# A change to a kernel

A Trainium2 kernel in raw Bass. Each change is traced through the code before it is run; then its result is given, and at the end why.

## The inputs

From the reference program:

~~~python
kernel_name = 'mk_flamingo_gated_d1_seqx_r4_828ff6'
~~~

The reference program's inputs, by name, type and shape:

~~~text
x: float32 [8, 256, 1024]
ctx_4096: float32 [8, 256, 1024]
g_xattn: float32 [1]
g_ffn: float32 [1]
L0_ffn_W: float32 [1024, 1024]
L0_ffn_b: float32 [1024]
L0_ffn_A: float32 [16, 16, 1024]
L0_ffn_B: float32 [16, 1024, 16]
L0_ffn_probs: float32 [16]
~~~

## The kernel

This version passes the check below. Parts that the changes do not touch are left out, as marked.

~~~python
from contextlib import ExitStack
import concourse.bass as bass
from concourse import mybir
F32 = mybir.dt.float32
F32R = mybir.dt.float32r
BF16 = mybir.dt.bfloat16
ALU = mybir.AluOpType
ACT = mybir.ActivationFunctionType
P = 128
BATCH, L, D = 8, 256, 1024
HALF = D // 2
UNITS = 2 * BATCH
TILES = HALF // P
KD = D // P
E, R = 16, 16
TOPK = 11
GONE = -3.0e38
EPS = 1e-5
FC, FS, NC, NS, IDENT = 0, P, 2 * P, 3 * P, 4 * P
MASK, NSIN = IDENT + P, IDENT + P + 1
CORR_C, CORR_S = NSIN + 1, NSIN + 1 + L
OUT = CORR_S + L
TABLE = OUT + 4 * L
T_FILLS = 6
XW_FILLS = 5
P1_STEPS = 4
P2_STEPS = 5
TOP_STEPS = 23
RS_STEPS = (5, 4)
FIX_STEPS = 4
RING = 4
PREPARED_PE = {(-1, "scores"): (0, 2), (-1, "end"): (2, 4), (0, "values"): (4, 8), (0, "scores"): (8, 10),
               (0, "end"): (10, 11), (1, "values"): (11, 16)}
PREPARED_ACT = {(-1, "scores"): (0, 2), (0, "softmax"): (2, 6), (0, "values"): (6, 7), (0, "scores"): (7, 9), (0, "end"): (9, 11),
                (1, "softmax"): (11, 16)}
PREPARED_DVE = {(-1, "end"): (0, 2), (0, "max"): (2, 3), (0, "replaced"): (3, 4), (0, "max again"): (4, 5),
# ... lines 37 to 39 left out
def live(v, n):
    return not isinstance(v, int) or 0 <= v < n
def some(v):
    return not isinstance(v, int) or v > 0
def most(v, n):
    return min(v, n) if isinstance(v, int) else v
def blocks(prepared, slot, place):
    return range(*prepared.get((slot, place), (0, 0))) if isinstance(slot, int) else ()
def apart(eng, turns):
    eng.sem_inc(turns, 1)
def build(nc, x, ctx_kv, v_last, g_attn, g_ffn, W, bias, A, B, probs, table, out):
    with ExitStack() as ctx:
        def sb(name, shape, dt=F32):
            return ctx.enter_context(nc.sbuf_tensor(name, shape, dt))
        def sem(name):
            return ctx.enter_context(nc.semaphore(name))
        tab = sb("tab", [P, TABLE])
        w_hi = sb("w_hi", [P, KD, D], F32R)
        w_lo = sb("w_lo", [P, KD, D], F32R)
        xr = sb("xr", [P, RING, 2, D])
        qh = sb("qh", [P, 2, HALF])
        vt = sb("vt", [P, 2, D])
        vl = sb("vl", [P, D])
        eq, oq, ev, ov = (sb(n, [P, HALF]) for n in ("eq", "oq", "ev", "ov"))
        Q = sb("Q", [P, 2, HALF])
        Q_cross = sb("Q_cross", [P, 2, HALF])
        V = sb("V", [P, 2, 4, HALF])
        Wsp = sb("Wsp", [P, 4, HALF])
        W_cross = sb("W_cross", [P, 4, HALF])
        wfold = sb("wfold", [P, 2, HALF])
        corr = sb("corr", [P, TILES, L])
        left = sb("left", [P, TILES, L])
        prob = sb("prob", [P, TILES, L])
        top = sb("top", [P, TILES, 16])
        top_rel = sb("top_rel", [P, TILES, TOPK])
# ... lines 75 to 86 left out
        g_in, g_t = sb("g_in", [P, 2]), sb("g_t", [P, 2])
        pr = sb("pr", [P, 2])
        t_ps, xw_ps, c_ps, fo_ps = (ctx.enter_context(nc.psum_tensor(n, [P, 2, 512], F32))
                                    for n in ("t_ps", "xw_ps", "c_ps", "fo_ps"))
        pB = xr[:, 3, :, :]
        A_sb = [xhat, gbias]
        spare = [xr[:, 2, :, :].rearrange("p r d -> p (r d)")
                 ] + [a[:, :, :].rearrange("p k n -> p (k n)") for a in (Wsp, W_cross)]
        W_rows = [spare[k // 2 % 3][:, k % 2 * D:(k % 2 + 1) * D] for k in range(KD)]
        ident = tab[:, IDENT:IDENT + P]
        mask = tab[:, MASK:MASK + 1]
        ld_tab, ld_x, ld_v, ld_vl, ld_g = (sem(n) for n in ("ld_tab", "ld_x", "ld_v", "ld_vl", "ld_g"))
        ld_B, ld_A, ld_probs, ld_bias = (sem(n) for n in ("ld_B", "ld_A", "ld_probs", "ld_bias"))
        ld_W = [sem(f"ld_W{k}") for k in range(KD)]
        ld_basis = sem("ld_basis")
        st_out = [sem("st_lo"), sem("st_hi")]
        g_ready, gbias_ready, basis_ready, consts_ready = (sem(n) for n in ("g_ready", "gbias_ready", "basis_ready",
                                                                           "consts_ready"))
        pB_done, prep_full, prep_sum, prep_hi, prep_lo = (sem(n) for n in ("pB_done", "prep_full", "prep_sum",
                                                                          "prep_hi", "prep_lo"))
        xw_full, xw_evac, t_full, t_evac = (sem(n) for n in ("xw_full", "xw_evac", "t_full", "t_evac"))
        ft_full, ft_hi, ft_lo, f_full, f_evac = (sem(n) for n in ("ft_full", "ft_hi", "ft_lo", "f_full", "f_evac"))
        o_full, x1_step, c_full, c_evac = (sem(n) for n in ("o_full", "x1_step", "c_full", "c_evac"))
        top_step, top_act, exp_done = (sem(n) for n in ("top_step", "top_act", "exp_done"))
        p1_step, p2_step, nyq1, nyq2, fix_step = (sem(n) for n in ("p1_step", "p2_step", "nyq1", "nyq2", "fix_step"))
# ... lines 112 to 117 left out
        def x_tile(b, r):
            return xr[:, b & (RING - 1), r, :]
        def x_half(b, r, h):
            return xr[:, b & (RING - 1), r, h * HALF:(h + 1) * HALF]
        def all_slots(eng, slot):
            for i in (-1, 0, 1):
                slot(i, 0)
                slot(i, 1)
            with eng.Fori(2, 7) as i:
                slot(i, 0)
                slot(i, 1)
            for i in (7, 8, 9):
                slot(i, 0)
                slot(i, 1)
        @block.sync
        def _(sp):
            sp.dma_start(xr[:, 0, :, :], x[0]).then_inc(ld_x, 16)
            sp.dma_start(tab[:, 0:CORR_C], table[:, 0:CORR_C]).then_inc(ld_tab, 16)
            sp.dma_start(vt[:, :, :], ctx_kv[0]).then_inc(ld_v, 16)
            sp.dma_start(g_in[:, 0:1], g_attn.partition_broadcast(P)).then_inc(ld_g, 16)
            sp.dma_start(g_in[:, 1:2], g_ffn.partition_broadcast(P)).then_inc(ld_g, 16)
            sp.dma_start(vl[:, :], v_last[0].partition_broadcast(P)).then_inc(ld_vl, 16)
            for q in range(2):
                sp.dma_start(pr[:, q:q + 1],
                             probs[q * 8:(q + 1) * 8].unsqueeze(1).broadcast_to((8, R)).unsqueeze(2)
                             ).then_inc(ld_probs, 16)
            sp.dma_start(pB, B.rearrange("(a p) o -> p a o", p=P)).then_inc(ld_B, 16)
            for q in range(2):
                sp.dma_start(A_sb[q][:, :], A.rearrange("e r d -> (e r) d")[q * P:(q + 1) * P]).then_inc(ld_A, 16)
            sp.dma_start(tab[:, CORR_C:TABLE], table[:, CORR_C:TABLE]).then_inc(ld_basis, 16)
            for k in range(6):
                sp.dma_start(W_rows[k], W[k * P:(k + 1) * P]).then_inc(ld_W[k], 16)
            sp.wait_ge(ld_x, 16)
            sp.dma_start(xr[:, 1, :, :], x[1]).then_inc(ld_x, 16)
            sp.wait_ge(kv_fold, 4)
            sp.wait_ge(ld_v, 16)
            sp.dma_start(vt[:, :, :], ctx_kv[1]).then_inc(ld_v, 16)
            for k in (6, 7):
                sp.wait_ge(prep_lo, 2 * (k - 5))
                sp.dma_start(W_rows[k], W[k * P:(k + 1) * P]).then_inc(ld_W[k], 16)
            def body(i):
                if live(i - 2, BATCH):
                    sp.wait_ge(f_evac, 2 * (i - 2) + 2)
                    apart(sp, sp_turns)
                    sp.dma_start(out[i - 2, 1], x_tile(i - 2, 1)).then_inc(st_out[1], 16)
                if live(i + 1, BATCH):
                    sp.wait_ge(fix_step, FIX_STEPS * (2 * i + 2))
                    sp.wait_ge(ld_vl, 16 * (i + 1))
                    sp.dma_start(vl[:, :], v_last[i + 1].partition_broadcast(P)).then_inc(ld_vl, 16)
                if live(i - 1, BATCH):
                    sp.wait_ge(f_evac, 2 * (i - 1) + 1)
                    apart(sp, sp_turns)
                    sp.dma_start(out[i - 1, 0], x_tile(i - 1, 0)).then_inc(st_out[0], 16)
                if live(i + 2, BATCH):
                    sp.wait_ge(kv_fold, 4 * (i + 2))
                    apart(sp, sp_turns)
                    sp.wait_ge(ld_v, 16 * (i + 2))
                    sp.dma_start(vt[:, :, :], ctx_kv[i + 2]).then_inc(ld_v, 16)
                    if not isinstance(i, int) or i >= 2:
                        for r in range(2):
                            sp.wait_ge(st_out[r], 16 * (i - 1))
                    else:
                        sp.wait_ge(prep_lo, 2 * KD)
                    sp.wait_ge(ld_x, 16 * (i + 2))
                    apart(sp, sp_turns)
                    sp.dma_start(xr[:, (i + 2) & (RING - 1), :, :], x[i + 2]).then_inc(ld_x, 16)
            body(0)
            sp.dma_start(gbias[:, :], bias.partition_broadcast(P)).then_inc(ld_bias, 16)
            body(1)
            with sp.Fori(2, 6) as i:
                body(i)
            for i in (6, 7, 8, 9):
                body(i)
            for r in range(2):
                sp.wait_ge(st_out[r], 16 * BATCH)
        @block.tensor
        def _(pe):
            mm = nc.tensor.matmul
            pe.wait_ge(ld_tab, 16)
            def prepare_weights(u, place):
                for n in blocks(PREPARED_PE, u, place):
                    k, q = n // 2, n % 2
                    cols = slice(q * HALF, (q + 1) * HALF)
                    if n == 0:
                        pe.wait_ge(ld_A, 32)
                        pe.wait_ge(pB_done, 2)
                    if n >= 2:
                        pe.wait_ge(prep_sum, n - 1)
                    for a in range(2):
                        last = mm(fo_ps[:, q, :], A_sb[a][:, k * P:(k + 1) * P], pB[:, a, cols],
                                  start=(a == 0), stop=(a == 1))
                    last.then_inc(prep_full, 1)
            def transform(v, fills):
                for k in fills:
                    c, src = ((FC, eq), (FS, oq), (FC, ev), (FS, ov), (NC, ov), (NS, ev))[k]
                    if k >= 2 or some(v):
                        pe.wait_ge(t_evac, T_FILLS * v + k - 1)
                    mm(t_ps[:, k % 2, :], tab[:, c:c + P], src[:, :], start=True, stop=True).then_inc(t_full, 1)
            def slot(i, s):
                u = 2 * i + s
                v = u - 1
                if live(v, UNITS):
# ... lines 220 to 222 left out
                    for f in range(2):
                        for t in range(TILES):
                            last = nc.tensor.transpose(xw_ps[:, f, t * P:(t + 1) * P],
                                                       prob[:, t, f * P:(f + 1) * P], ident)
                    last.then_inc(xw_full, 1)
                j = u - 3
                if live(u + 1, UNITS):
# ... lines 230 to 233 left out
                for f in range(2):
                    if live(v, UNITS):
                        for k, (c, fold) in list(enumerate(((FC, 0), (FS, 1), (NC, 1), (NS, 0))))[2 * f:2 * f + 2]:
                            pe.wait_ge(xw_evac, XW_FILLS * v + max(k, 1))
                            mm(xw_ps[:, k % 2, :], tab[:, c:c + P], wfold[:, fold, :],
                               start=True, stop=True).then_inc(xw_full, 1)
                    if live(j, UNITS):
                        if f == 0:
# ... lines 242 to 245 left out
                        for k in range(4):
                            last = nc.tensor.transpose(t_ps[:, f, k * P:(k + 1) * P],
                                                       xhat[:, (4 * f + k) * P:(4 * f + k + 1) * P], ident)
                        last.then_inc(ft_full, 1)
                if live(j, UNITS):
                    pe.wait_ge(x1_step, most(u - 1, UNITS))
# ... lines 252 to 261 left out
                    for q in range(2):
                        for k in range(KD):
                            last = mm(fo_ps[:, q, :], xT_lo[:, k, :], w_hi[:, k, q * HALF:(q + 1) * HALF],
                                      start=False, stop=(k == KD - 1))
                    last.then_inc(f_full, 1)
                prepare_weights(u, "values")
                v = u + 1
                if live(v, UNITS):
                    pe.wait_ge(kv_fold, 2 * (v + 1))
                    if live(j, UNITS):
                        pe.wait_ge(ft_lo, j + 1)
                    transform(v, (2, 3, 4, 5))
                v = u - 1
                if live(v, UNITS):
                    pe.wait_ge(p2_step, P2_STEPS * (v + 1))
                    pe.wait_ge(nyq2, v + 1)
                    if some(v):
                        pe.wait_ge(x1_step, v)
                    else:
                        pe.wait_ge(basis_ready, 1)
                        pe.wait_ge(prep_sum, 2 * KD)
                    if live(j, UNITS):
                        pe.wait_ge(f_evac, j + 1)
                    for r in range(2):
                        for k, spec in enumerate((Wsp[:, 0, :], W_cross[:, 0, :], Wsp[:, 2, :], W_cross[:, 2, :])):
                            c = OUT + k * L + r * P
                            last = mm(fo_ps[:, r, :], tab[:, c:c + P], spec, start=(k == 0), stop=(k == 3))
                    last.then_inc(o_full, 1)
                prepare_weights(u, "scores")
                v = u + 1
                if live(v, UNITS):
                    if isinstance(u, int) and u == -1:
                        pe.wait_ge(ld_basis, 16)
                    pe.wait_ge(p1_step, P1_STEPS * (v + 1))
                    pe.wait_ge(nyq1, v + 1)
                    if some(v):
                        pe.wait_ge(c_evac, 2 * v)
                    for n in range(2):
                        for t in (2 * n, 2 * n + 1):
                            ps = c_ps[:, n, (t % 2) * L:(t % 2 + 1) * L]
                            mm(ps, Q[:, 0, t * P:(t + 1) * P], tab[:, CORR_C:CORR_C + L], start=True, stop=False)
                            last = mm(ps, Q_cross[:, 0, t * P:(t + 1) * P], tab[:, CORR_S:CORR_S + L],
                                      start=False, stop=True)
                        last.then_inc(c_full, 1)
                prepare_weights(u, "end")
            all_slots(pe, slot)
        @block.scalar
        def _(act):
            def prepare_weights(u, place):
                for n in blocks(PREPARED_ACT, u, place):
                    k, q = n // 2, n % 2
                    cols = slice(q * HALF, (q + 1) * HALF)
                    act.wait_ge(prep_sum, n + 1)
                    nc.scalar.activation(w_hi[:, k, cols], W_rows[k][:, cols], ACT.Copy, scale=g_t[:, 1:2]
                                         ).then_inc(prep_hi, 1)
            def gates():
                act.wait_ge(ld_g, 32)
                nc.scalar.activation(g_t[:, :], g_in[:, :], ACT.Tanh).then_inc(g_ready, 1)
                act.preload_act_table_set("natural_log_exp_and_others")
            def gated_basis():
                act.wait_ge(g_ready, 1)
                act.wait_ge(ld_basis, 16)
                nc.scalar.activation(tab[:, OUT:OUT + 4 * L], tab[:, OUT:OUT + 4 * L], ACT.Copy,
                                     scale=g_t[:, 0:1]).then_inc(basis_ready, 1)
            def normalize(r, b, j):
                act.wait_ge(rs_step[1], RS_STEPS[1] * (b + 1))
                if some(j):
                    act.wait_ge(ft_full, 2 * j)
                apart(act, act_turns)
                nc.scalar.activation(xhat[:, :], x_tile(b, r), ACT.Identity, bias=shift[1][:, r:r + 1],
                                     scale=rstd[1][:, r:r + 1]).then_inc(xhat_done, 1)
            def copy_spectra(v, fills, h):
                for k in fills:
                    act.wait_ge(t_full, T_FILLS * v + k + 1)
                    if k == 0 and some(v):
                        act.wait_ge(c_full, 2 * v)
                    if k == 2 and some(v - 1):
                        act.wait_ge(p2_step, P2_STEPS * (v - 2) + 2)
                    dst = Q[:, k, :] if k < 2 else V[:, h, k - 2, :]
                    nc.scalar.activation(dst, t_ps[:, k % 2, :], ACT.Copy).then_inc(t_evac, 1)
            def next_rows(i):
                scrap = qh[:, :, :].bitcast(BF16)
                act.wait_ge(ld_x, 16 * (i + 2))
                if some(i + 1):
                    act.wait_ge(q_fold, 4 * (i + 1))
                    act.wait_ge(rs_step[0], RS_STEPS[0] * (i + 1))
                apart(act, act_turns)
                for r in range(2):
                    nc.scalar.activation(scrap[:, r, :], x_tile(i + 1, r), ACT.Identity,
                                         accum_out=row_sum[:, r:r + 1]).then_inc(sum_done, 1)
                act.wait_ge(rs_step[0], RS_STEPS[0] * (i + 1) + 1)
                apart(act, act_turns)
                for r in range(2):
                    nc.scalar.activation(scrap[:, r, :], x_tile(i + 1, r), ACT.Square,
                                         bias=minus_mean[:, r:r + 1],
                                         accum_out=row_sq[:, r:r + 1]).then_inc(sq_done, 1)
            def slot(i, s):
                u = 2 * i + s
                if isinstance(u, int) and u == -1:
                    gates()
                v = u - 1
                if live(v, UNITS):
                    act.wait_ge(xw_full, XW_FILLS * v + 1)
                    nc.scalar.activation(wfold[:, :, :], xw_ps[:, :, :], ACT.Copy).then_inc(xw_evac, 1)
                if s == 1 and live(i - 1, BATCH):
                    normalize(0, i - 1, 2 * (i - 1))
                if live(u + 1, UNITS):
                    copy_spectra(u + 1, (0, 1), 1 - s)
                def copy_weight_spectra(fills):
                    for k in fills:
                        act.wait_ge(xw_full, XW_FILLS * v + k + 2)
                        if k == 0 and some(v):
                            act.wait_ge(o_full, v)
                        elif k == 0:
                            act.wait_ge(prep_lo, 8)
                        nc.scalar.activation(Wsp[:, k, :], xw_ps[:, k % 2, :], ACT.Copy).then_inc(xw_evac, 1)
                j = u - 3
                for f in range(2):
                    if live(v, UNITS):
                        copy_weight_spectra((2 * f, 2 * f + 1))
                    if live(j, UNITS):
                        act.wait_ge(ft_full, 2 * j + f + 1)
                        nc.scalar.activation(xT_hi[:, 4 * f:4 * f + 4, :],
                                             t_ps[:, f, :].rearrange("p (k n) -> p k n", k=4),
                                             ACT.Copy).then_inc(ft_hi, 1)
                prepare_weights(u, "softmax")
                if live(u, UNITS):
                    act.wait_ge(top_step, TOP_STEPS * u + 13)
                    nc.scalar.activation(top_exp[:, :, :], top_rel[:, :, :], ACT.Exp).then_inc(top_act, 1)
                    act.wait_ge(top_step, TOP_STEPS * u + 19)
                    nc.scalar.activation(log_sum[:, :], top_sum[:, :], ACT.Ln).then_inc(top_act, 1)
                    act.wait_ge(top_step, TOP_STEPS * u + 20)
                    for t in range(TILES):
                        nc.scalar.activation(prob[:, t, :], corr[:, t, :], ACT.Exp,
                                             bias=exp_bias[:, t:t + 1]).then_inc(exp_done, 1)
                early = not live(j, UNITS) and u != -2
                if s == 0 and live(i + 1, BATCH) and not early:
                    next_rows(i)
                prepare_weights(u, "values")
                v = u + 1
                if live(v, UNITS):
                    copy_spectra(v, (2, 3, 4, 5), 1 - s)
                if s == 0 and live(i + 1, BATCH) and early:
                    next_rows(i)
                if isinstance(u, int) and u == -1:
                    gated_basis()
                w = u + 2
                if live(w, UNITS):
                    act.wait_ge(rs_step[0], RS_STEPS[0] * (i + 2))
                    if some(w):
                        act.wait_ge(q_fold, 2 * w)
                    apart(act, act_turns)
                    for r in range(2):
                        nc.scalar.activation(qh[:, r, :], x_half(i + 1, r, s), ACT.Identity,
                                             bias=shift[0][:, r:r + 1],
                                             scale=rstd[0][:, r:r + 1]).then_inc(qhat_done, 1)
                prepare_weights(u, "scores")
                v = u + 1
                if live(v, UNITS):
                    for n in range(2):
                        act.wait_ge(c_full, 2 * v + n + 1)
                        nc.scalar.activation(corr[:, 2 * n:2 * n + 2, :],
                                             c_ps[:, n, :].rearrange("p (t l) -> p t l", t=2),
                                             ACT.Copy).then_inc(c_evac, 1)
                prepare_weights(u, "end")
                if s == 1 and live(i - 1, BATCH):
# ... lines 428 to 430 left out
        def _(dve):
            tt = nc.vector.tensor_tensor
            stt = nc.vector.scalar_tensor_tensor
            def expert_weights():
                dve.wait_ge(ld_probs, 32)
                dve.wait_ge(ld_B, 16)
                for a in range(2):
                    tt(pB[:, a, :], pB[:, a, :], pr[:, a:a + 1].broadcast_to((P, D)), ALU.mult
                       ).then_inc(pB_done, 1)
            def prepare_weights(u, place):
                for n in blocks(PREPARED_DVE, u, place):
                    k, q = n // 2, n % 2
                    rows = W_rows[k][:, q * HALF:(q + 1) * HALF]
                    dve.wait_ge(ld_W[k], 16)
                    dve.wait_ge(prep_full, n + 1)
                    tt(rows, fo_ps[:, q, :], rows, ALU.add).then_inc(prep_sum, 1)
                    for m in ([n - 1] if n >= 1 else []) + ([n] if n == 2 * KD - 1 else []):
                        k, q = m // 2, m % 2
                        cols = slice(q * HALF, (q + 1) * HALF)
                        dve.wait_ge(prep_hi, m + 1)
                        stt(out=w_lo[:, k, cols], in0=W_rows[k][:, cols], scalar=g_t[:, 1:2],
                            in1=w_hi[:, k, cols].bitcast(F32), op0=ALU.mult, op1=ALU.subtract).then_inc(prep_lo, 1)
            def layer_stats(b, h):
                if h == 0 and some(b):
# ... lines 455 to 465 left out
            def slot(i, s):
# ... lines 467 to 508 left out
                    def pairs(a):
                        return a.rearrange("p (g c) n -> p g c n", g=2)
# ... lines 511 to 522 left out
                if live(v, UNITS):
                    dve.wait_ge(p2_step, p2 + 1)
                    tt(Wsp[:, :, :], V[:, h, :, :], Wsp[:, :, :], ALU.mult).then_inc(p2_step, 1)
                    tt(W_cross[:, 0::2, :], W_cross[:, 0::2, :], W_cross[:, 1::2, :], ALU.subtract
                       ).then_inc(p2_step, 1)
                    dve.wait_ge(p2_step, p2 + 2)
                    stt(out=Wsp[:, 0, :], in0=Wsp[:, 1, :], scalar=mask, in1=Wsp[:, 0, :], op0=ALU.mult,
                        op1=ALU.add).then_inc(p2_step, 1)
                    tt(Wsp[:, 2, :], Wsp[:, 2, :], Wsp[:, 3, :], ALU.add).then_inc(p2_step, 1)
                if live(u, UNITS):
                    dve.wait_ge(exp_done, TILES * (u + 1))
                    stt(out=left[:, :, :], in0=left[:, :, :], scalar=0.95 * GONE, in1=prob[:, :, :],
                        op0=ALU.is_le, op1=ALU.mult).then_inc(top_step, 1)
                    dve.wait_ge(top_step, base + 21)
                    for f, op in enumerate((ALU.add, ALU.subtract)):
# ... lines 538 to 547 left out
                if live(v, UNITS):
                    p1 = P1_STEPS * v
                    K = V[:, h, 0:2, :]
                    if isinstance(u, int) and u == -1:
                        dve.wait_ge(ld_tab, 16)
                    dve.wait_ge(t_evac, T_FILLS * v + 4)
                    if some(v):
                        dve.wait_ge(c_full, 2 * v)
                    tt(Q_cross[:, :, :], Q[:, :, :], K[:, ::-1, :], ALU.mult).then_inc(p1_step, 1)
                    dve.wait_ge(p1_step, p1 + 1)
                    tt(Q[:, :, :], Q[:, :, :], K, ALU.mult).then_inc(p1_step, 1)
                    tt(Q_cross[:, 0, :], Q_cross[:, 0, :], Q_cross[:, 1, :], ALU.subtract).then_inc(p1_step, 1)
                    dve.wait_ge(p1_step, p1 + 2)
                    stt(out=Q[:, 0, :], in0=Q[:, 1, :], scalar=mask, in1=Q[:, 0, :], op0=ALU.mult, op1=ALU.add
                        ).then_inc(p1_step, 1)
                prepare_weights(u, "scores")
                w = u + 2
                if live(w, UNITS):
                    if some(w):
                        dve.wait_ge(t_full, T_FILLS * w)
                    dve.wait_ge(ld_v, 16 * (i + 2))
                    kv = [vt[:, r, s * HALF:(s + 1) * HALF] for r in range(2)]
                    tt(ev[:, :], kv[0], kv[1], ALU.add).then_inc(kv_fold, 1)
                    tt(ov[:, :], kv[0], kv[1], ALU.subtract).then_inc(kv_fold, 1)
                if isinstance(u, int) and u == -2:
                    expert_weights()
                prepare_weights(u, "end")
                v = u - 1
                if live(v, UNITS):
                    b = i - 1 if s == 0 else i
                    dve.wait_ge(o_full, v + 1)
                    rows = xr[:, b & (RING - 1), :, h * HALF:(h + 1) * HALF]
                    tt(rows, rows, fo_ps[:, :, :], ALU.add).then_inc(x1_step, 1)
                    dve.wait_ge(x1_step, v + 1)
                    layer_stats(b, h)
            all_slots(dve, slot)
        @block.gpsimd
        def _(pool):
            ptt = nc.gpsimd.tensor_tensor
            for c, value in enumerate((-0.5, EPS, -1.0, float(L), 1.0 / D, -1.0 / D, 1.0)):
                nc.gpsimd.memset(consts[:, c, :], value).then_inc(consts_ready, 1)
            pool.wait_ge(consts_ready, 7)
            one_row = consts[0:1, 6, 0:1].broadcast_to((1, HALF))
            minus_half, eps, minus_one, steps, one_dth, minus_dth = (consts[:, c, :] for c in range(6))
            def query_scales(b):
                step, done = rs_step[0], RS_STEPS[0] * b
                pool.wait_ge(sum_done, 2 * (b + 1))
                ptt(minus_mean[:, :], row_sum[:, :], minus_dth, ALU.mult).then_inc(step, 1)
                pool.wait_ge(sq_done, 2 * (b + 1))
                ptt(var_eps[0][:, :], row_sq[:, :], one_dth, ALU.mult).then_inc(step, 1)
                pool.wait_ge(step, done + 2)
                ptt(var_eps[0][:, :], var_eps[0][:, :], eps, ALU.add).then_inc(step, 1)
                pool.wait_ge(step, done + 3)
                ptt(rstd[0][:, :], var_eps[0][:, :], minus_half, ALU.pow).then_inc(step, 1)
                pool.wait_ge(step, done + 4)
                ptt(shift[0][:, :], minus_mean[:, :], rstd[0][:, :], ALU.mult).then_inc(step, 1)
            def row_scales(b):
                step, done = rs_step[1], RS_STEPS[1] * b
                pool.wait_ge(mv_done, 2 * (b + 1))
                ptt(var_eps[1][:, :], mv[:, :, 1], eps, ALU.add).then_inc(step, 1)
                pool.wait_ge(step, done + 1)
                ptt(rstd[1][:, :], var_eps[1][:, :], minus_half, ALU.pow).then_inc(step, 1)
                pool.wait_ge(step, done + 2)
                ptt(shift[1][:, :], mv[:, :, 0], rstd[1][:, :], ALU.mult).then_inc(step, 1)
                pool.wait_ge(step, done + 3)
                ptt(shift[1][:, :], shift[1][:, :], minus_one, ALU.mult).then_inc(step, 1)
            def gated_bias(b, r, j):
                pool.wait_ge(xhat_done, j + 1)
                ptt(x_tile(b, r), x_tile(b, r), gbias[:, :], ALU.add).then_inc(gb_added, 1)
            def slot(i, s):
                u = 2 * i + s
                if s == 1 and live(i - 1, BATCH):
                    if isinstance(i, int) and i == 1:
                        pool.wait_ge(ld_bias, 16)
                        pool.wait_ge(g_ready, 1)
                        ptt(gbias[:, :], gbias[:, :], g_t[:, 1:2].broadcast_to((P, D)), ALU.mult
                            ).then_inc(gbias_ready, 1)
                        pool.wait_ge(gbias_ready, 1)
                    gated_bias(i - 1, 0, 2 * (i - 1))
                v = u - 1
                if live(v, UNITS):
                    pool.wait_ge(p2_step, P2_STEPS * (v + 1))
                    ptt(W_cross[0:1, 0, :], Wsp[0:1, 1, :], one_row, ALU.mult).then_inc(nyq2, 1)
                if s == 0 and live(i + 1, BATCH):
                    if some(i + 1):
                        pool.wait_ge(qhat_done, 4 * (i + 1))
                    query_scales(i + 1)
                v = u + 1
                if live(v, UNITS):
                    pool.wait_ge(p1_step, P1_STEPS * (v + 1))
                    ptt(Q_cross[0:1, 0, :], Q[0:1, 1, :], one_row, ALU.mult).then_inc(nyq1, 1)
                w = u + 2
                if live(w, UNITS):
                    if some(w):
                        pool.wait_ge(t_full, T_FILLS * (w - 1) + 2)
                    pool.wait_ge(qhat_done, 2 * (w + 1))
                    ptt(eq[:, :], qh[:, 0, :], qh[:, 1, :], ALU.add).then_inc(q_fold, 1)
                    ptt(oq[:, :], qh[:, 0, :], qh[:, 1, :], ALU.subtract).then_inc(q_fold, 1)
                if s == 0 and live(i - 1, BATCH):
                    if some(i - 1):
                        pool.wait_ge(xhat_done, 2 * (i - 1))
                    row_scales(i - 1)
                v = u + 1
                if live(v, UNITS):
                    h = 1 - s
                    b = i if s == 0 else i + 1
                    cols = slice(h * HALF, (h + 1) * HALF)
                    fix = FIX_STEPS * v
                    pool.wait_ge(ld_vl, 16 * (b + 1))
                    ptt(vl[0:1, cols], vl[0:1, cols], steps[0:1, 0:1].broadcast_to((1, HALF)), ALU.mult
                        ).then_inc(fix_step, 1)
                    pool.wait_ge(fix_step, fix + 1)
                    ptt(V[0:1, h, 0, :], V[0:1, h, 0, :], vl[0:1, cols], ALU.add).then_inc(fix_step, 1)
                    pool.wait_ge(fix_step, fix + 2)
                    ptt(vl[:, cols], vl[:, cols], tab[:, NSIN:NSIN + 1].broadcast_to((P, HALF)), ALU.mult
                        ).then_inc(fix_step, 1)
                    pool.wait_ge(fix_step, fix + 3)
                    pool.wait_ge(t_evac, T_FILLS * (v + 1))
                    ptt(V[:, h, 3, :], V[:, h, 3, :], vl[:, cols], ALU.add).then_inc(fix_step, 1)
                if s == 1 and live(i - 1, BATCH):
                    gated_bias(i - 1, 1, 2 * (i - 1) + 1)
            all_slots(pool, slot)
def constants():
    import numpy as np
    f = np.arange(P)
    n = f + 0.5
    sine_f = f.copy()
    sine_f[0] = P
    odd = (2 * f + 1) * np.pi / L
    t = np.arange(L)
    rows = np.concatenate([t[:P], t[:P - 1:-1]])
    cos, sin = 2 * np.cos(2 * np.pi * np.outer(f, t) / L), -2 * np.sin(2 * np.pi * np.outer(f, t) / L)
    cos[0], sin[0] = 1.0, (-1.0) ** t
    scale = 1.0 / L
    parts = [
        np.cos(2 * np.pi * np.outer(n, f) / L), np.sin(2 * np.pi * np.outer(n, sine_f) / L),
        np.cos(np.outer(n, odd)), np.sin(np.outer(n, odd)),
        np.eye(P), (f > 0)[:, None], (-1.0 / np.sin(odd / 2) / np.where(f == 0, L, 1))[:, None],
        cos * scale, sin * scale,
        cos[:, rows] * scale / 2, sin[:, rows] * scale / 2,
        np.cos(np.outer(odd, rows)) * scale, -np.sin(np.outer(odd, rows)) * scale,
    ]
    return np.ascontiguousarray(np.concatenate(parts, axis=1).astype(np.float32))
def kernel(**inputs):
    import numpy as np
    import concourse.bacc as bacc
    from concourse.bass_utils import run_bass_kernel_spmd
    def paired(a):
        return np.ascontiguousarray(np.stack([a[:, :P], a[:, :P - 1:-1]], axis=2))
    data = {k: np.asarray(v) for k, v in inputs.items()}
    arrays = {
        "x": paired(data["x"]), "ctx": paired(data["ctx_4096"]),
        "v_last": np.ascontiguousarray(data["ctx_4096"][:, L - 1, :]),
        "g_xattn": data["g_xattn"], "g_ffn": data["g_ffn"], "W": data["L0_ffn_W"].T, "b": data["L0_ffn_b"],
        "A": data["L0_ffn_A"],
        "B": data["L0_ffn_B"].transpose(0, 2, 1).reshape(E * R, D), "probs": data["L0_ffn_probs"], "table": constants(),
    }
    arrays = {f"in_{k}": np.ascontiguousarray(v) for k, v in arrays.items()}
    nc = bacc.Bacc("TRN2", target_bir_lowering=False, num_devices=1)
    args = [nc.dram_tensor(k, v.shape, mybir.dt.from_np(v.dtype), kind="ExternalInput").ap()
            for k, v in arrays.items()]
    out = nc.dram_tensor("out", (BATCH, 2, P, D), F32, kind="ExternalOutput").ap()
    build(nc, *args, out)
    r = run_bass_kernel_spmd(nc, [arrays], core_ids=[0])
    got = r.results[0]["out"]
    return np.concatenate([got[:, 0], got[:, 1, ::-1]], axis=1)
~~~

## The check

Each version is built for the chip and then run in the instruction-level simulator with its race detector on. The run must end, and the outputs must be finite and agree with the reference within bounds. A version can fail by a data race, a semaphore race, a deadlock, NaN or inf, wrong values, a read of memory that it has not written, or a refusal by the build. The simulator fills memory that was never written with NaN and refuses most reads of bytes that still belong to an earlier tile.

## Change 1, to the kernel above

~~~diff
--- before.py
+++ after.py
@@ -18,9 +18,9 @@
 EPS = 1e-5
 FC, FS, NC, NS, IDENT = 0, P, 2 * P, 3 * P, 4 * P
 MASK, NSIN = IDENT + P, IDENT + P + 1
-CORR_C, CORR_S = NSIN + 1, NSIN + 1 + L
-OUT = CORR_S + L
-TABLE = OUT + 4 * L
+TABLE = NSIN + 1
+CORR, OUT = 0, 2 * L
+INVERSE = OUT + 4 * L
 T_FILLS = 6
 XW_FILLS = 5
 P1_STEPS = 4
@@ -47,13 +47,18 @@
     return range(*prepared.get((slot, place), (0, 0))) if isinstance(slot, int) else ()
 def apart(eng, turns):
     eng.sem_inc(turns, 1)
-def build(nc, x, ctx_kv, v_last, g_attn, g_ffn, W, bias, A, B, probs, table, out):
+def build(nc, x, ctx_kv, v_last, g_attn, g_ffn, W, bias, A, B, probs, table, inverse, out):
     with ExitStack() as ctx:
         def sb(name, shape, dt=F32):
             return ctx.enter_context(nc.sbuf_tensor(name, shape, dt))
         def sem(name):
             return ctx.enter_context(nc.semaphore(name))
+        def whole_and_split(name, shape):
+            with nc.sbuf_tensor(name, shape, F32) as whole:
+                pass
+            return whole, sb(f"{name}_r", shape, F32R)
         tab = sb("tab", [P, TABLE])
+        inv_hi, inv_lo = sb("inv_hi", [P, INVERSE], F32R), sb("inv_lo", [P, INVERSE], F32R)
         w_hi = sb("w_hi", [P, KD, D], F32R)
         w_lo = sb("w_lo", [P, KD, D], F32R)
         xr = sb("xr", [P, RING, 2, D])
@@ -61,11 +66,11 @@
         vt = sb("vt", [P, 2, D])
         vl = sb("vl", [P, D])
         eq, oq, ev, ov = (sb(n, [P, HALF]) for n in ("eq", "oq", "ev", "ov"))
-        Q = sb("Q", [P, 2, HALF])
-        Q_cross = sb("Q_cross", [P, 2, HALF])
+        QX, QX_r = whole_and_split("QX", [P, 4, HALF])
+        WX, WX_r = whole_and_split("WX", [P, 8, HALF])
+        Q, Q_cross = QX[:, 0:2, :], QX[:, 2:4, :]
+        Wsp, W_cross = WX[:, 0:4, :], WX[:, 4:8, :]
         V = sb("V", [P, 2, 4, HALF])
-        Wsp = sb("Wsp", [P, 4, HALF])
-        W_cross = sb("W_cross", [P, 4, HALF])
         wfold = sb("wfold", [P, 2, HALF])
         corr = sb("corr", [P, TILES, L])
         left = sb("left", [P, TILES, L])
@@ -91,17 +96,19 @@
         pB = xr[:, 3, :, :]
         A_sb = [xhat, gbias]
         spare = [xr[:, 2, :, :].rearrange("p r d -> p (r d)")
-                 ] + [a[:, :, :].rearrange("p k n -> p (k n)") for a in (Wsp, W_cross)]
+                 ] + [WX[:, 4 * a:4 * a + 4, :].rearrange("p k n -> p (k n)") for a in range(2)]
+        inv_corr = corr[:, 0:2, :].rearrange("p t l -> p (t l)")
+        inv_out = prob[:, :, :].rearrange("p t l -> p (t l)")
         W_rows = [spare[k // 2 % 3][:, k % 2 * D:(k % 2 + 1) * D] for k in range(KD)]
         ident = tab[:, IDENT:IDENT + P]
         mask = tab[:, MASK:MASK + 1]
         ld_tab, ld_x, ld_v, ld_vl, ld_g = (sem(n) for n in ("ld_tab", "ld_x", "ld_v", "ld_vl", "ld_g"))
         ld_B, ld_A, ld_probs, ld_bias = (sem(n) for n in ("ld_B", "ld_A", "ld_probs", "ld_bias"))
         ld_W = [sem(f"ld_W{k}") for k in range(KD)]
-        ld_basis = sem("ld_basis")
+        ld_inv, inv_hi_done, inv_lo_done = (sem(n) for n in ("ld_inv", "inv_hi_done", "inv_lo_done"))
+        cs_hi, cs_lo, os_hi, os_lo = (sem(n) for n in ("cs_hi", "cs_lo", "os_hi", "os_lo"))
         st_out = [sem("st_lo"), sem("st_hi")]
-        g_ready, gbias_ready, basis_ready, consts_ready = (sem(n) for n in ("g_ready", "gbias_ready", "basis_ready",
-                                                                           "consts_ready"))
+        g_ready, gbias_ready, consts_ready = (sem(n) for n in ("g_ready", "gbias_ready", "consts_ready"))
         pB_done, prep_full, prep_sum, prep_hi, prep_lo = (sem(n) for n in ("pB_done", "prep_full", "prep_sum",
                                                                           "prep_hi", "prep_lo"))
         xw_full, xw_evac, t_full, t_evac = (sem(n) for n in ("xw_full", "xw_evac", "t_full", "t_evac"))
@@ -132,7 +139,7 @@
         @block.sync
         def _(sp):
             sp.dma_start(xr[:, 0, :, :], x[0]).then_inc(ld_x, 16)
-            sp.dma_start(tab[:, 0:CORR_C], table[:, 0:CORR_C]).then_inc(ld_tab, 16)
+            sp.dma_start(tab[:, :], table).then_inc(ld_tab, 16)
             sp.dma_start(vt[:, :, :], ctx_kv[0]).then_inc(ld_v, 16)
             sp.dma_start(g_in[:, 0:1], g_attn.partition_broadcast(P)).then_inc(ld_g, 16)
             sp.dma_start(g_in[:, 1:2], g_ffn.partition_broadcast(P)).then_inc(ld_g, 16)
@@ -144,7 +151,8 @@
             sp.dma_start(pB, B.rearrange("(a p) o -> p a o", p=P)).then_inc(ld_B, 16)
             for q in range(2):
                 sp.dma_start(A_sb[q][:, :], A.rearrange("e r d -> (e r) d")[q * P:(q + 1) * P]).then_inc(ld_A, 16)
-            sp.dma_start(tab[:, CORR_C:TABLE], table[:, CORR_C:TABLE]).then_inc(ld_basis, 16)
+            sp.dma_start(inv_corr, inverse[:, CORR:OUT]).then_inc(ld_inv, 16)
+            sp.dma_start(inv_out, inverse[:, OUT:INVERSE]).then_inc(ld_inv, 16)
             for k in range(6):
                 sp.dma_start(W_rows[k], W[k * P:(k + 1) * P]).then_inc(ld_W[k], 16)
             sp.wait_ge(ld_x, 16)
@@ -273,35 +281,48 @@
                     transform(v, (2, 3, 4, 5))
                 v = u - 1
                 if live(v, UNITS):
-                    pe.wait_ge(p2_step, P2_STEPS * (v + 1))
-                    pe.wait_ge(nyq2, v + 1)
+                    pe.wait_ge(os_hi, 2 * (v + 1))
                     if some(v):
                         pe.wait_ge(x1_step, v)
                     else:
-                        pe.wait_ge(basis_ready, 1)
+                        pe.wait_ge(inv_hi_done, 2)
+                        pe.wait_ge(inv_lo_done, 2)
                         pe.wait_ge(prep_sum, 2 * KD)
                     if live(j, UNITS):
                         pe.wait_ge(f_evac, j + 1)
+                    planes = (0, 4, 2, 6)
                     for r in range(2):
-                        for k, spec in enumerate((Wsp[:, 0, :], W_cross[:, 0, :], Wsp[:, 2, :], W_cross[:, 2, :])):
+                        for k, plane in enumerate(planes):
                             c = OUT + k * L + r * P
-                            last = mm(fo_ps[:, r, :], tab[:, c:c + P], spec, start=(k == 0), stop=(k == 3))
+                            for basis in (inv_hi, inv_lo):
+                                mm(fo_ps[:, r, :], basis[:, c:c + P], WX_r[:, plane + 1, :],
+                                   start=(k == 0 and basis is inv_hi), stop=False)
+                    pe.wait_ge(os_lo, 2 * (v + 1))
+                    for r in range(2):
+                        for k, plane in enumerate(planes):
+                            c = OUT + k * L + r * P
+                            last = mm(fo_ps[:, r, :], inv_hi[:, c:c + P], WX_r[:, plane, :],
+                                      start=False, stop=(k == 3))
                     last.then_inc(o_full, 1)
                 prepare_weights(u, "scores")
                 v = u + 1
                 if live(v, UNITS):
                     if isinstance(u, int) and u == -1:
-                        pe.wait_ge(ld_basis, 16)
-                    pe.wait_ge(p1_step, P1_STEPS * (v + 1))
-                    pe.wait_ge(nyq1, v + 1)
+                        pe.wait_ge(inv_hi_done, 1)
+                        pe.wait_ge(inv_lo_done, 1)
+                    pe.wait_ge(cs_lo, v + 1)
                     if some(v):
                         pe.wait_ge(c_evac, 2 * v)
                     for n in range(2):
                         for t in (2 * n, 2 * n + 1):
                             ps = c_ps[:, n, (t % 2) * L:(t % 2 + 1) * L]
-                            mm(ps, Q[:, 0, t * P:(t + 1) * P], tab[:, CORR_C:CORR_C + L], start=True, stop=False)
-                            last = mm(ps, Q_cross[:, 0, t * P:(t + 1) * P], tab[:, CORR_S:CORR_S + L],
-                                      start=False, stop=True)
+                            cols = slice(t * P, (t + 1) * P)
+                            for part in range(2):
+                                basis = slice(CORR + part * L, CORR + (part + 1) * L)
+                                hi, lo = QX_r[:, 2 * part + 1, cols], QX_r[:, 2 * part, cols]
+                                mm(ps, hi, inv_hi[:, basis], start=(part == 0), stop=False)
+                                mm(ps, hi, inv_lo[:, basis], start=False, stop=False)
+                                last = mm(ps, lo, inv_hi[:, basis], start=False, stop=(part == 1))
                         last.then_inc(c_full, 1)
                 prepare_weights(u, "end")
             all_slots(pe, slot)
@@ -318,11 +339,12 @@
                 act.wait_ge(ld_g, 32)
                 nc.scalar.activation(g_t[:, :], g_in[:, :], ACT.Tanh).then_inc(g_ready, 1)
                 act.preload_act_table_set("natural_log_exp_and_others")
-            def gated_basis():
+            def inverse_table():
+                act.wait_ge(ld_inv, 32)
+                nc.scalar.activation(inv_hi[:, CORR:OUT], inv_corr, ACT.Copy).then_inc(inv_hi_done, 1)
                 act.wait_ge(g_ready, 1)
-                act.wait_ge(ld_basis, 16)
-                nc.scalar.activation(tab[:, OUT:OUT + 4 * L], tab[:, OUT:OUT + 4 * L], ACT.Copy,
-                                     scale=g_t[:, 0:1]).then_inc(basis_ready, 1)
+                nc.scalar.activation(inv_hi[:, OUT:INVERSE], inv_out, ACT.Copy, scale=g_t[:, 0:1]
+                                     ).then_inc(inv_hi_done, 1)
             def normalize(r, b, j):
                 act.wait_ge(rs_step[1], RS_STEPS[1] * (b + 1))
                 if some(j):
@@ -359,6 +381,7 @@
                 u = 2 * i + s
                 if isinstance(u, int) and u == -1:
                     gates()
+                    inverse_table()
                 v = u - 1
                 if live(v, UNITS):
                     act.wait_ge(xw_full, XW_FILLS * v + 1)
@@ -394,6 +417,12 @@
                     for t in range(TILES):
                         nc.scalar.activation(prob[:, t, :], corr[:, t, :], ACT.Exp,
                                              bias=exp_bias[:, t:t + 1]).then_inc(exp_done, 1)
+                v = u - 1
+                if live(v, UNITS):
+                    act.wait_ge(nyq2, v + 1)
+                    for a in range(2):
+                        nc.scalar.activation(WX_r[:, 4 * a + 1:4 * a + 4:2, :], WX[:, 4 * a:4 * a + 4:2, :], ACT.Copy
+                                             ).then_inc(os_hi, 1)
                 early = not live(j, UNITS) and u != -2
                 if s == 0 and live(i + 1, BATCH) and not early:
                     next_rows(i)
@@ -403,8 +432,6 @@
                     copy_spectra(v, (2, 3, 4, 5), 1 - s)
                 if s == 0 and live(i + 1, BATCH) and early:
                     next_rows(i)
-                if isinstance(u, int) and u == -1:
-                    gated_basis()
                 w = u + 2
                 if live(w, UNITS):
                     act.wait_ge(rs_step[0], RS_STEPS[0] * (i + 2))
@@ -415,8 +442,13 @@
                         nc.scalar.activation(qh[:, r, :], x_half(i + 1, r, s), ACT.Identity,
                                              bias=shift[0][:, r:r + 1],
                                              scale=rstd[0][:, r:r + 1]).then_inc(qhat_done, 1)
+                v = u + 1
+                if live(v, UNITS):
+                    act.wait_ge(p1_step, P1_STEPS * (v + 1))
+                    nc.scalar.activation(Q_cross[0:1, 0, :], Q[0:1, 1, :], ACT.Copy).then_inc(nyq1, 1)
+                    act.wait_ge(nyq1, v + 1)
+                    nc.scalar.activation(QX_r[:, 1::2, :], QX[:, 0::2, :], ACT.Copy).then_inc(cs_hi, 1)
                 prepare_weights(u, "scores")
-                v = u + 1
                 if live(v, UNITS):
                     for n in range(2):
                         act.wait_ge(c_full, 2 * v + n + 1)
@@ -571,6 +603,18 @@
                     tt(ov[:, :], kv[0], kv[1], ALU.subtract).then_inc(kv_fold, 1)
                 if isinstance(u, int) and u == -2:
                     expert_weights()
+                v = u + 1
+                if live(v, UNITS):
+                    if isinstance(u, int) and u == -1:
+                        dve.wait_ge(inv_hi_done, 2)
+                        tt(inv_lo[:, CORR:OUT], inv_corr, inv_hi[:, CORR:OUT].bitcast(F32), ALU.subtract
+                           ).then_inc(inv_lo_done, 1)
+                        stt(out=inv_lo[:, OUT:INVERSE], in0=inv_out, scalar=g_t[:, 0:1],
+                            in1=inv_hi[:, OUT:INVERSE].bitcast(F32), op0=ALU.mult, op1=ALU.subtract
+                            ).then_inc(inv_lo_done, 1)
+                    dve.wait_ge(cs_hi, v + 1)
+                    tt(QX_r[:, 0::2, :], QX[:, 0::2, :], QX_r[:, 1::2, :].bitcast(F32), ALU.subtract
+                       ).then_inc(cs_lo, 1)
                 prepare_weights(u, "end")
                 v = u - 1
                 if live(v, UNITS):
@@ -628,14 +672,14 @@
                 if live(v, UNITS):
                     pool.wait_ge(p2_step, P2_STEPS * (v + 1))
                     ptt(W_cross[0:1, 0, :], Wsp[0:1, 1, :], one_row, ALU.mult).then_inc(nyq2, 1)
+                    for a in range(2):
+                        pool.wait_ge(os_hi, 2 * v + a + 1)
+                        ptt(WX_r[:, 4 * a:4 * a + 4:2, :], WX[:, 4 * a:4 * a + 4:2, :],
+                            WX_r[:, 4 * a + 1:4 * a + 4:2, :].bitcast(F32), ALU.subtract).then_inc(os_lo, 1)
                 if s == 0 and live(i + 1, BATCH):
                     if some(i + 1):
                         pool.wait_ge(qhat_done, 4 * (i + 1))
                     query_scales(i + 1)
-                v = u + 1
-                if live(v, UNITS):
-                    pool.wait_ge(p1_step, P1_STEPS * (v + 1))
-                    ptt(Q_cross[0:1, 0, :], Q[0:1, 1, :], one_row, ALU.mult).then_inc(nyq1, 1)
                 w = u + 2
                 if live(w, UNITS):
                     if some(w):
@@ -657,6 +701,7 @@
                     ptt(vl[0:1, cols], vl[0:1, cols], steps[0:1, 0:1].broadcast_to((1, HALF)), ALU.mult
                         ).then_inc(fix_step, 1)
                     pool.wait_ge(fix_step, fix + 1)
+                    pool.wait_ge(p1_step, P1_STEPS * (v + 1))
                     ptt(V[0:1, h, 0, :], V[0:1, h, 0, :], vl[0:1, cols], ALU.add).then_inc(fix_step, 1)
                     pool.wait_ge(fix_step, fix + 2)
                     ptt(vl[:, cols], vl[:, cols], tab[:, NSIN:NSIN + 1].broadcast_to((P, HALF)), ALU.mult
@@ -679,15 +724,17 @@
     cos, sin = 2 * np.cos(2 * np.pi * np.outer(f, t) / L), -2 * np.sin(2 * np.pi * np.outer(f, t) / L)
     cos[0], sin[0] = 1.0, (-1.0) ** t
     scale = 1.0 / L
-    parts = [
+    forward = [
         np.cos(2 * np.pi * np.outer(n, f) / L), np.sin(2 * np.pi * np.outer(n, sine_f) / L),
         np.cos(np.outer(n, odd)), np.sin(np.outer(n, odd)),
         np.eye(P), (f > 0)[:, None], (-1.0 / np.sin(odd / 2) / np.where(f == 0, L, 1))[:, None],
+    ]
+    inverse = [
         cos * scale, sin * scale,
         cos[:, rows] * scale / 2, sin[:, rows] * scale / 2,
         np.cos(np.outer(odd, rows)) * scale, -np.sin(np.outer(odd, rows)) * scale,
     ]
-    return np.ascontiguousarray(np.concatenate(parts, axis=1).astype(np.float32))
+    return [np.concatenate(t, axis=1).astype(np.float32) for t in (forward, inverse)]
 def kernel(**inputs):
     import numpy as np
     import concourse.bacc as bacc
@@ -695,12 +742,14 @@
     def paired(a):
         return np.ascontiguousarray(np.stack([a[:, :P], a[:, :P - 1:-1]], axis=2))
     data = {k: np.asarray(v) for k, v in inputs.items()}
+    forward, inverse = constants()
     arrays = {
         "x": paired(data["x"]), "ctx": paired(data["ctx_4096"]),
         "v_last": np.ascontiguousarray(data["ctx_4096"][:, L - 1, :]),
         "g_xattn": data["g_xattn"], "g_ffn": data["g_ffn"], "W": data["L0_ffn_W"].T, "b": data["L0_ffn_b"],
         "A": data["L0_ffn_A"],
-        "B": data["L0_ffn_B"].transpose(0, 2, 1).reshape(E * R, D), "probs": data["L0_ffn_probs"], "table": constants(),
+        "B": data["L0_ffn_B"].transpose(0, 2, 1).reshape(E * R, D), "probs": data["L0_ffn_probs"], "table": forward,
+        "inverse": inverse,
     }
     arrays = {f"in_{k}": np.ascontiguousarray(v) for k, v in arrays.items()}
     nc = bacc.Bacc("TRN2", target_bir_lowering=False, num_devices=1)
~~~

### Trace

1. Hunks in order.
 - Constants: `TABLE` becomes 514 columns. A new `inverse` input has `CORR`=0, `OUT`=512, `INVERSE`=1536.
 - Buffers: `inv_hi`, `inv_lo` (F32R) are added. Q/Q_cross become views of `QX`, Wsp/W_cross views of `WX`, each with an F32R twin at the same bytes (`whole_and_split`).
 - `spare` is taken from `WX`. `inv_corr`/`inv_out` are staging views of `corr`/`prob`.
 - Semaphores: two out (`ld_basis`, `basis_ready`), seven in (`ld_inv`, `inv_hi_done`, `inv_lo_done`, `cs_hi`, `cs_lo`, `os_hi`, `os_lo`).
 - SP: one table load, two inverse loads on `ld_inv`.
 - PE: output and score matmuls become three-product F32R sums in `fo_ps` and `c_ps`.
 - ACT: `inverse_table`, `os_hi` copies, Nyquist copy `nyq1`, `cs_hi` copy.
 - DVE: `inv_lo`, `cs_lo`. Pool: `os_lo`, `nyq1` removed, a `p1_step` wait added to the fix.
 - Host: `constants` returns two arrays; `inverse` is passed.

2. Space, bytes per partition. w_hi+w_lo 65536, xr 32768, qh 4096, vt 8192, vl 4096, eq/oq/ev/ov 8192, QX 8192, WX 16384, V 16384, wfold 4096, corr+left+prob 12288, top+top_rel 432: 180656. The unprinted xhat, gbias, xT_hi and xT_lo, if a row of D floats each by their use, add 16384: 197040. tab 2056 and inv 12288 give 211384. The Trainium skill gives 224 KiB less 16 KiB, about 208 KiB, leaving 1608. The remaining names (top_exp 176, scales, consts 56, g_in, g_t, pr) look like a few hundred bytes, but some declarations are left out. It appears to fit, narrowly.

3. Do the twins share bytes? `with nc.sbuf_tensor(name, shape, F32) as whole: pass` frees, then `sb(f"{name}_r", shape, F32R)` takes an equal size next. With scoped allocation the second lands on the freed address. Names differ. Each plane read as F32R by PE is written under the F32R name: odd planes by ACT, even planes by DVE or Pool. No later buffer takes those bytes, since `_r` holds them.

4. Inverse table. `ld_inv` totals 32 and ACT waits 32. `inv_corr` holds 2×256=512 columns, `inv_out` 4×256=1024; both match. ACT in slot -1 writes `inv_hi`, with `g_ready` before the scaled half. DVE waits `inv_hi_done` 2, so g_t is also ready. Can `corr` be overwritten early? ACT's copies into corr wait `c_full` 1, and PE waits `inv_lo_done` 1, DVE's read of corr. `prob` is overwritten in slot 0 after top_step 20, later DVE work. Both ordered. PE's first output sum waits 2 and 2.

5. Score path, v=0 (slot -1). p1_step reaches 4; ACT copies `Q[0:1,1,:]` into `Q_cross[0:1,0,:]`, waits `nyq1` 1, then writes planes 1,3 from planes 0,2. The wait covers the same-engine read-after-write and the write over plane 1. DVE waits `cs_hi` 1 and replaces planes 0,2 by value minus hi; input and output match element for element. PE waits `cs_lo` 1, which includes cs_hi. Middle v=7: p1_step 32, nyq1 8, cs 8. Last v=15: 64, 16, 16. Next unit: ACT's k=0 Q write waits `c_full` 2v, after every PE read of QX_r. Closed.

6. Output path, v=0 (slot 1). Pool waits p2_step 5, writes W_cross row 0, nyq2=1. ACT waits nyq2 1, writes planes 1,3 then 5,7; os_hi 1, 2. Pool waits os_hi 1, writes planes 0,2 while ACT reads 4,6 (disjoint), then os_hi 2 for 4,6. Pool's read of plane 1 precedes nyq2, so ACT's overwrite is ordered. PE reads odd planes after os_hi 2, even after os_lo 2. v=15: nyq2 16, os 32. The next Wsp write waits `o_full` v, after all those reads. DVE's first W_cross write is left out.

7. PSUM. `fo_ps[:, r, :]` is one bank per r; each has one start, at k=0 with inv_hi, and the second pass has start=False, so the two open groups lie in different banks. In `c_ps` two tiles share a bank; the second start clears bits only after the first tile's six products finished. The Trainium skill says cleared bits leave data in place. Closed.

8. Removed Pool `nyq1` took its p1_step wait with it. The fix writes `V[0:1,h,0,:]`, which DVE reads as K; the added `pool.wait_ge(p1_step, P1_STEPS * (v + 1))` restores the order. It also carries DVE's ld_tab wait ahead of Pool's read of `tab`. Closed.

9. Cycles through Pool? Pool now waits os_hi before `query_scales(i + 1)`. ACT gives os_hi before `next_rows(i)` in both the early and late places; os_hi needs nyq2, which Pool gives first. PE's output waits os_lo, and nothing Pool did before it waits for o_full of this unit. Closed.

10. Cycles through weight preparation? PE's scores wait for cs_lo, which on DVE follows `prepare_weights(u, "scores")`. Slot -1: PE emits n=0,1 before its scores; DVE takes 0,1 at "end", after cs_lo; ACT's cs_hi precedes its "scores" blocks. No cycle. Slot 0: PE emits up to n=9 before its scores, n=10 after. A DVE "scores" range including n=10 would close a cycle, but that part of PREPARED_DVE is left out. ACT's hi for m=9 lies at "end", after c_full, which fits DVE's n=10 at "end" but does not prove it. Slot 1: ACT's n=11..15 precede os_hi, and PE's values blocks precede its output. Closed as printed.

11. W staging. k=2,3 use WX planes 0–3, k=4,5 planes 4–7, as before. ACT's Wsp write waits prep_lo 8, covering n=4..7; reuse of planes 4–7 rests on unprinted DVE lines that the diff leaves untouched.

12. Operand rules. Every new matmul has F32R on both sides. Pool touches SBUF only. ACT's Copy of row 0 and the stepped planes start at partition 0; the Trainium skill puts Copy in every table set. Dropping lo×lo costs only a second-order term. Host argument order `table, inverse, out` matches build.

13. Weighing: no printed line leaves an access unordered. The riskiest new access is the in-place split of WX, closed by `pool.wait_ge(os_hi, 2 * v + a + 1)` and `pe.wait_ge(os_lo, 2 * (v + 1))`. What remains open is the thin space margin and the unseen DVE preparation ranges. The forecast is a pass.

Verdict before the run: it passes the check (chance of passing: 73 in 100).

### Result

The version passed the check.

## Why change 1 passed

A near version failed with a data race:

~~~text
RaceCondition: Single-core race (core 0)
WRITE(V) without proper synchronization with prior op READ(V) which is DVE instruction #5, but this WRITE is only synchronized with DVE instructions through #2.
Prior Instruction I-2304 : DVE TensorTensor wait:S[t_evac]>=4 out=[dt.float32@QX_set+1024:[[2048, 128], [1, 1024]]] in=[dt.float32@QX_set:[[2048, 128], [1, 1024]], dt.float32@V_set+512:[[4096, 128], [-512, 2], [1, 512]]] op=AluOpType.mult  update:S[p1_step]++1
Current Instruction I-3162 :  PL TensorTensor wait:S[fix_step]>=1 out=[dt.float32@V_set:[[4096, 1], [1, 512]]] in=[dt.float32@V_set:[[4096, 1], [1, 512]], dt.float32@vl_set:[[1024, 1], [1, 512]]] op=AluOpType.add  update:S[fix_step]++1
~~~

From that version to this one:

~~~diff
--- before.py
+++ after.py
@@ -443,5 +443,4 @@
                                              bias=shift[0][:, r:r + 1],
                                              scale=rstd[0][:, r:r + 1]).then_inc(qhat_done, 1)
-                prepare_weights(u, "scores")
                 v = u + 1
                 if live(v, UNITS):
@@ -450,4 +449,6 @@
                     act.wait_ge(nyq1, v + 1)
                     nc.scalar.activation(QX_r[:, 1::2, :], QX[:, 0::2, :], ACT.Copy).then_inc(cs_hi, 1)
+                prepare_weights(u, "scores")
+                if live(v, UNITS):
                     for n in range(2):
                         act.wait_ge(c_full, 2 * v + n + 1)
@@ -701,4 +702,5 @@
                         ).then_inc(fix_step, 1)
                     pool.wait_ge(fix_step, fix + 1)
+                    pool.wait_ge(p1_step, P1_STEPS * (v + 1))
                     ptt(V[0:1, h, 0, :], V[0:1, h, 0, :], vl[0:1, cols], ALU.add).then_inc(fix_step, 1)
                     pool.wait_ge(fix_step, fix + 2)
~~~

The place most easily broken is Pool's repair of the value spectrum, `ptt(V[0:1, h, 0, :], V[0:1, h, 0, :], vl[0:1, cols], ALU.add)`. DVE reads the same bytes as `K` in its first two multiplies for that unit. Before the change, Pool's `nyq1` block waited for `p1_step` ahead of the repair, and that wait protected these lines. The change moves the Nyquist copy to ACT, so Pool's wait goes with it.

The added `pool.wait_ge(p1_step, P1_STEPS * (v + 1))` replaces it. DVE increments `p1_step` four times per unit, so 4(v + 1) means both reads of `K` have finished.

The near version lacks this line. The diff also moves ACT's `prepare_weights(u, "scores")` below the copy that gives `cs_hi`: in slot -1 its wait for `prep_sum` 1 would otherwise stand ahead of the `cs_hi` that DVE awaits before it prepares blocks 0 and 1. The message does not concern that move; it names exactly that pair: I-2304 reads `V_set` and updates `p1_step`, while I-3162 writes `V_set` after waiting only for `fix_step`, synchronized with DVE only through #2.

The wait also carries DVE's `t_evac` wait of 6v + 4, past the copy that fills plane 0. It is not the only order for Pool's read of that fresh plane: in every unit but the last, Pool's `qhat_done` wait ahead of the repair is met by ACT only after its copies into `V` for that unit.

The deciding rule comes from the message: a write must be synchronized with the prior read. The Trainium skill says engines run in parallel and synchronize only through semaphores.

On a chip. No chip run of this version is shown, and a pass in the simulator leaves that open.

The trace in hindsight. The forecast was right. Step 8 decided it: it names the wait lost with Pool's `nyq1` block and the line restoring it.

Step 1 is false: "`TABLE` becomes 514 columns". `IDENT` is 512, `MASK` 640, `NSIN` 641, so `TABLE` is 642. Step 2 carries this on: "tab 2056" should be 2568, "211384" should be 211896, and "leaving 1608" should be about 1,000, on that step's own assumed sizes.

Step 2 rested on left-out declarations, step 10 on left-out `PREPARED_DVE` ranges and step 11 on left-out DVE lines. The pass settles, for the build and simulator, the doubts about fit, shared twin bytes and a preparation cycle.

To carry over. When an instruction moves to another engine and takes its semaphore wait along, check which later accesses on the old engine relied on that wait, even for a different buffer.
